# A change to a kernel

A Trainium2 kernel in raw Bass. Each change is traced through the code before it is run; then its result is given, and at the end why.

## The inputs

From the reference program:

~~~python
kernel_name = 'mk_dlrm_tower_d1_rec_r8_9929d6'
~~~

The reference program's inputs, by name, type and shape:

~~~text
dense_ctx: float32 [1024, 16]
ids: int32 [1024, 32]
tbl_0: float32 [12500, 32]
tbl_1: float32 [1250, 32]
tbl_2: float32 [125000, 32]
tbl_3: float32 [12500, 32]
tbl_4: float32 [12500, 32]
tbl_5: float32 [12500, 32]
tbl_6: float32 [1000, 32]
tbl_7: float32 [125000, 32]
tbl_8: float32 [125000, 32]
tbl_9: float32 [12500, 32]
tbl_10: float32 [1000, 32]
tbl_11: float32 [1000, 32]
tbl_12: float32 [1000, 32]
tbl_13: float32 [1000, 32]
tbl_14: float32 [1000, 32]
tbl_15: float32 [1250, 32]
tbl_16: float32 [125000, 32]
tbl_17: float32 [1250, 32]
tbl_18: float32 [1000, 32]
tbl_19: float32 [125000, 32]
tbl_20: float32 [125000, 32]
tbl_21: float32 [125000, 32]
tbl_22: float32 [1000, 32]
tbl_23: float32 [1250, 32]
tbl_24: float32 [1250, 32]
tbl_25: float32 [12500, 32]
tbl_26: float32 [1250, 32]
tbl_27: float32 [1250, 32]
tbl_28: float32 [1000, 32]
tbl_29: float32 [1000, 32]
tbl_30: float32 [1000, 32]
tbl_31: float32 [1250, 32]
W_top1: float32 [145, 512]
b_top1: float32 [512]
W_top2: float32 [512, 256]
b_top2: float32 [256]
W_top3: float32 [256, 1]
L0_rec_W0: float32 [128, 1024]
L0_rec_b0: float32 [128]
L0_rec_W1: float32 [128, 2048]
L0_rec_b1: float32 [128]
L0_rec_W2: float32 [1, 2048]
L0_rec_b2: float32 [1]
~~~

## The kernel

This version passes the check below.

~~~python
from contextlib import ExitStack
import concourse.bass as bass
from concourse import mybir
F32 = mybir.dt.float32
F32R = mybir.dt.float32r
I32 = mybir.dt.int32
ALU = mybir.AluOpType
ACT = mybir.ActivationFunctionType
AX_X = mybir.AxisListType.X
P = 128
BANK = 512
BATCH, FIELDS, DIM = 1024, 32, 32
HID = 64
CHUNK = 1024
ROWS = CHUNK // DIM
CHUNKS = BATCH * DIM // CHUNK
QUADS = P // FIELDS
PART = CHUNK // QUADS
GATHERS = PART // DIM
ROLLS = 4
H_ROLL = 16
UNROLL = 4
PAIR = 2
PAIRS0 = ROLLS // PAIR
PAIRS1 = ROLLS
RING = 3
SPLIT_RING = 2
PLAIN_U, PLAIN_B = (1,), 3
DENSE = 16
TOP1, TOP2 = 512, 256
M1, M2 = TOP1 // P, TOP2 // P
def x_shift(quad, b):
    return ROLLS * quad + b
def first0(c):
    return (c - 1) * (PAIRS0 + PAIRS1) + PAIRS0 if not isinstance(c, int) or c > 0 else 0
def first1(c):
    return c * (PAIRS0 + PAIRS1) + PAIRS0 + (0 if is_last(c) else PAIRS0)
def slot0(c):
    return first0(c) % RING if isinstance(c, int) else first0(1) % RING
def slot1(c):
    return first1(c) % RING if isinstance(c, int) else first1(1) % RING
def is_plain(u, b):
    return u in PLAIN_U and b == PLAIN_B
def splits_before(group, u, b):
    in_group = [not is_plain(v, k) for v in range(UNROLL) for k in range(PAIRS1)]
    return group * sum(in_group) + sum(in_group[:u * PAIRS1 + b])
def is_last(c):
    return isinstance(c, int) and c == CHUNKS - 1
def not_first(c, n=1):
    return not isinstance(c, int) or c >= n
assert (PAIRS0 + PAIRS1) % RING == 0 and PAIRS1 % SPLIT_RING == 0
def build_tower(nc, gather_ids, row_base, table, w0, w0_swapped, w1_whole, w1_split, w2, b0, b1, b2,
                dense_t, wt1a, wt1b, bt1, wt2, bt2, wt3, out):
    with ExitStack() as ctx:
        def sb(name, shape, dt=F32):
            return ctx.enter_context(nc.sbuf_tensor(name, shape, dt))
        def psum(name, cols):
            return ctx.enter_context(nc.psum_tensor(name, [P, cols], F32))
        def sem(name):
            return ctx.enter_context(nc.semaphore(name))
        x_dram = nc.dram_tensor("x_dram", [CHUNKS, 2, FIELDS, CHUNK], F32).ap()
        w0_sb = sb("w0_sb", [P, ROLLS, P])
        w16_sb = sb("w16_sb", [P, QUADS, P], F32R)
        w1_plain = sb("w1_plain", [P, PAIR, P])
        w1_sb = sb("w1_sb", [P, PAIRS1 * PAIR, P])
        w1_hi = sb("w1_hi", [P, PAIRS1 * PAIR, P], F32R)
        w1_lo = sb("w1_lo", [P, PAIRS1 * PAIR, P], F32R)
        w2_sb = sb("w2_sb", [P, QUADS, HID])
        b0_sb = sb("b0_sb", [P, 1])
        b1_sb = sb("b1_sb", [P, 1])
        b2_sb = sb("b2_sb", [P, 1])
        half_ones = sb("half_ones", [P, FIELDS])
        wt1a_sb = sb("wt1a_sb", [P, TOP1])
        wt1b_sb = sb("wt1b_sb", [P, TOP1])
        wt2_sb = sb("wt2_sb", [P, M1, TOP2])
        wt3_sb = sb("wt3_sb", [P, M2])
        bt1_sb = sb("bt1_sb", [P, M1])
        bt2_sb = sb("bt2_sb", [P, M2])
        ids_sb = sb("ids_sb", [P, CHUNKS * GATHERS], I32)
        base_sb = sb("base_sb", [P, UNROLL * GATHERS], I32)
        rows_sb = sb("rows_sb", [P, UNROLL * GATHERS], I32)
        table_warm = sb("table_warm", [P, 1])
        gathered = sb("gathered", [P, UNROLL, PART])
        x_part = sb("x_part", [P, 2, PART])
        x_part16 = sb("x_part16", [P, 2, PART])
        x_base = sb("x_base", [P, 2, CHUNK])
        x_roll = sb("x_roll", [P, 2, ROLLS, CHUNK])
        h_roll = sb("h_roll", [P, 2, ROLLS, CHUNK])
        raw16 = sb("raw16", [P, PART])
        hi16 = sb("hi16", [P, PART], F32R)
        lo16 = sb("lo16", [P, PART], F32R)
        prod = sb("prod", [P, RING, PAIR, CHUNK])
        raw = sb("raw", [P, PAIR, CHUNK])
        prod_hi = sb("prod_hi", [P, SPLIT_RING, PAIR, CHUNK], F32R)
        prod_lo = sb("prod_lo", [P, SPLIT_RING, PAIR, CHUNK], F32R)
        direct = sb("direct", [P, 2, CHUNK])
        h2 = sb("h2", [P, 2, BANK])
        h2v = sb("h2v", [P, UNROLL, BANK])
        z2_sb = sb("z2_sb", [P, BANK])
        z2_sum = sb("z2_sum", [P, CHUNKS // UNROLL * (BANK // DIM)])
        top_a = sb("top_a", [P, BATCH])
        top_b = sb("top_b", [P, BATCH])
        w0_swap = h2v[:, 0, :].rearrange("p (t n) -> p t n", n=P)
        w16_raw = h2v[:, 1, :].rearrange("p (t n) -> p t n", n=P)
        w1_raw = h2v[:, 2:4, :].rearrange("p a (t n) -> p (a t) n", n=P)
        w16_swap = z2_sb[:, :].rearrange("p (t n) -> p t n", n=P)
        w16_rest = h2[:, 0, :].rearrange("p (t n) -> p t n", n=P)
        mlp1 = h_roll[:, 0, :, :]
        mlp2 = x_roll[:, 0, 0:M2, :]
        y_sb = direct[0:1, 0, :]
        z0_ps = psum("z0_ps", CHUNK)
        z1_ps = psum("z1_ps", CHUNK)
        v_ps = psum("v_ps", BANK)
        z2_ps = psum("z2_ps", BANK)
        mlp_ps = psum("mlp_ps", 2 * BANK)
        mlp_banks = [t[:, k * BANK:(k + 1) * BANK] for t in (z0_ps, z1_ps, mlp_ps) for k in range(2)]
        ids_loaded = sem("ids_loaded")
        rows_made = sem("rows_made")
        gather_done = [sem(f"gather_done{u}") for u in range(UNROLL)]
        x_stored = [sem(f"x_stored{s}") for s in range(2)]
        x_base_loaded = [sem(f"x_base_loaded{s}") for s in range(2)]
        x_part_loaded = [sem(f"x_part_loaded{s}") for s in range(2)]
        x_roll_loaded = [[sem(f"x_roll_loaded{s}_{b}") for b in range(ROLLS)] for s in range(2)]
        w0_loaded = sem("w0_loaded")
        w1_loaded = sem("w1_loaded")
        biases_loaded = sem("biases_loaded")
        mlp_loaded = sem("mlp_loaded")
        w16_loaded = sem("w16_loaded")
        w0_ready = sem("w0_ready")
        w16_summed = sem("w16_summed")
        w16_hi_ready = sem("w16_hi_ready")
        w16_rest_ready = sem("w16_rest_ready")
        w16_rest_placed = sem("w16_rest_placed")
        w16_ready = sem("w16_ready")
        w1_hi_ready = sem("w1_hi_ready")
        w1_ready = sem("w1_ready")
        ones_zeroed = sem("ones_zeroed")
        ones_ready = sem("ones_ready")
        top_b_zeroed = sem("top_b_zeroed")
        raw16_ready = sem("raw16_ready")
        hi16_ready = sem("hi16_ready")
        lo16_ready = sem("lo16_ready")
        prod_ready = sem("prod_ready")
        prod_used = sem("prod_used")
        raw_ready = sem("raw_ready")
        hi_ready = sem("hi_ready")
        lo_ready = sem("lo_ready")
        split_used = sem("split_used")
        v_done = sem("v_done")
        z2_done = sem("z2_done")
        h1_ready = sem("h1_ready")
        h1_rolled = [[sem(f"h1_rolled{s}_{a}") for a in range(1, ROLLS)] for s in range(2)]
        direct0_ready = sem("direct0_ready")
        direct1_ready = sem("direct1_ready")
        h2_ready = sem("h2_ready")
        h2v_ready = sem("h2v_ready")
        direct_summed = sem("direct_summed")
        z2_relu = sem("z2_relu")
        z2_summed = sem("z2_summed")
        z2_row = sem("z2_row")
        mlp_done = sem("mlp_done")
        mlp_relu = sem("mlp_relu")
        y_ready = sem("y_ready")
        y_stored = sem("y_stored")
        def wait(eng, s, value):
            if not isinstance(value, int) or value > 0:
                eng.wait_ge(s, value)
        def settled(eng, value):
            return value if isinstance(value, int) else eng.snap(eng.to_reg(value))
        def over_chunks(eng, step):
            groups = CHUNKS // UNROLL
            for u in range(UNROLL):
                step(u, u, 0)
            with eng.Fori(1, groups - 1) as group:
                for u in range(UNROLL):
                    step(group * UNROLL + u, u, group)
            for u in range(UNROLL):
                step((groups - 1) * UNROLL + u, u, groups - 1)
        def rows_of_z2(eng, half):
            eng.wait_ge(z2_summed, CHUNKS // UNROLL)
            row = top_b[0:1, :].rearrange("p (g u h r) -> p u h g r", u=UNROLL, h=2, r=BANK // DIM)
            for u in range(UNROLL):
                p = FIELDS * u + half
                eng.dma_start(row[:, u, half, :, :], z2_sum[p:p + 1, :].rearrange("p (g r) -> p g r", r=BANK // DIM)
                              ).then_inc(z2_row, 16)
        block = ctx.enter_context(nc.Block())
        @block.gpsimd
        def _(pool):
            nc.gpsimd.memset(half_ones[:, :], 0.0).then_inc(ones_zeroed, 1)
            pool.wait_ge(ones_zeroed, 1)
            nc.gpsimd.memset(half_ones[0:HID, 0:1], 1.0).then_inc(ones_ready, 1)
            nc.gpsimd.memset(half_ones[HID:P, 1:2], 1.0).then_inc(ones_ready, 1)
            pool.wait_ge(ids_loaded, 32)
            pool.wait_ge(ones_ready, 2)
            def gather_group(group):
                cols = UNROLL * GATHERS
                made = settled(pool, group + 1)
                for u in range(UNROLL):
                    wait(pool, gather_done[u], 16 * GATHERS * group)
                    if not isinstance(group, int):
                        pool.wait_ge(x_stored[u % 2], 16 * (group * UNROLL + u - UNROLL - u % 2 + 2))
                nc.gpsimd.tensor_tensor(rows_sb[:, :], ids_sb[:, bass.ds(group * cols, cols)], base_sb[:, :],
                                        ALU.add).then_inc(rows_made, 1)
                pool.wait_ge(ids_loaded, 32)
                pool.wait_ge(rows_made, made)
                for u in range(UNROLL):
                    for g in range(GATHERS):
                        col = u * GATHERS + g
                        nc.gpsimd.indirect_dma_start(
                            gathered[:, u, g * DIM:(g + 1) * DIM], None, table,
                            bass.IndirectOffsetOnAxis(ap=rows_sb[:, col:col + 1], axis=0),
                        ).then_inc(gather_done[u], 16)
            gather_group(0)
            with pool.Fori(1, CHUNKS // UNROLL) as group:
                gather_group(group)
        @block.sync
        def _(sp):
            def store_x(c, u):
                at = c * (2 * FIELDS * CHUNK)
                sp.wait_ge(gather_done[u], 16 * GATHERS * ((c - u) // UNROLL + 1) if isinstance(c, int)
                           else (c - u) * (16 * GATHERS // UNROLL) + 16 * GATHERS)
                for copy in range(2):
                    to = bass.AP(x_dram.tensor, at + copy * (FIELDS * CHUNK),
                                 [[PART, QUADS], [CHUNK, FIELDS], [1, PART]])
                    sp.dma_start(to, gathered[:, u, :]).then_inc(x_stored[u % 2], 16)
            def load_x(c, u):
                s = u % 2
                at = c * (2 * FIELDS * CHUNK)
                reuses = not_first(c, 2)
                stored = settled(sp, 16 * (c - s + 2))
                if reuses:
                    before = settled(sp, c - 1)
                    products0_before = settled(sp, first0(c - 2) + PAIRS0)
                    products1_before = [settled(sp, first1(c - 2) + b + 1) for b in range(ROLLS)]
                sp.wait_ge(x_stored[s], stored)
                if reuses:
                    sp.wait_ge(v_done, before)
                    sp.wait_ge(raw16_ready, before)
                    sp.wait_ge(prod_ready, products0_before)
                sp.dma_start(x_base[:, s, :], bass.AP(x_dram.tensor, at, [[0, QUADS], [CHUNK, FIELDS], [1, CHUNK]])
                             ).then_inc(x_base_loaded[s], 16)
                for b in range(ROLLS):
                    if reuses:
                        sp.wait_ge(prod_ready, products1_before[b])
                    src = bass.AP(x_dram.tensor, at + x_shift(0, b) * CHUNK,
                                  [[x_shift(1, 0) * CHUNK, QUADS], [CHUNK, FIELDS], [1, CHUNK]])
                    sp.dma_start(x_roll[:, s, b, :], src).then_inc(x_roll_loaded[s][b], 16)
                    if b == PAIR - 1:
                        sp.dma_start(x_part[:, s, :], bass.AP(x_dram.tensor, at,
                                                              [[PART, QUADS], [CHUNK, FIELDS], [1, PART]])
                                     ).then_inc(x_part_loaded[s], 16)
                        sp.dma_start(x_part16[:, s, :], bass.AP(x_dram.tensor, at + FIELDS // 2 * CHUNK,
                                                                [[PART, QUADS], [CHUNK, FIELDS], [1, PART]])
                                     ).then_inc(x_part_loaded[s], 16)
            def step(c, u, group):
                store_x(c, u)
                load_x(c, u)
            sp.dma_start(ids_sb[:, :], gather_ids).then_inc(ids_loaded, 16)
            over_chunks(sp, step)
            sp.wait_ge(top_b_zeroed, 1)
            rows_of_z2(sp, 1)
        @block.vector
        def _(dve):
            nc.vector.memset(top_b[:, :], 0.0).then_inc(top_b_zeroed, 1)
            dve.wait_ge(w0_loaded, 32)
            nc.vector.tensor_tensor(w0_sb[:, :, :], w0_sb[:, :, :], w0_swap, ALU.add).then_inc(w0_ready, 1)
            dve.wait_ge(w16_loaded, 32)
            nc.vector.tensor_tensor(w16_raw, w16_raw, w16_swap, ALU.add).then_inc(w16_summed, 1)
            dve.wait_ge(w16_summed, 1)
            nc.vector.tensor_copy(w16_sb[:, :, :], w16_raw).then_inc(w16_hi_ready, 1)
            dve.wait_ge(w16_hi_ready, 1)
            nc.vector.tensor_tensor(w16_rest, w16_raw, w16_sb[:, :, :], ALU.subtract).then_inc(w16_rest_ready, 1)
            def twice(ap):
                return ap.unsqueeze(1).to_broadcast([P, PAIR, CHUNK])
            def whole(n, slot, in0, in1):
                wait(dve, prod_used, n - RING + 1)
                nc.vector.tensor_tensor(prod[:, slot % RING, :, :], in0, in1, ALU.mult).then_inc(prod_ready, 1)
            def products0(c, u):
                s = u % 2
                dve.wait_ge(x_part_loaded[s], (c - s + 2) * 16)
                wait(dve, lo16_ready, c)
                nc.vector.tensor_tensor(raw16[:, :], x_part[:, s, :], x_part16[:, s, :], ALU.mult
                                        ).then_inc(raw16_ready, 1)
                dve.wait_ge(x_base_loaded[s], (c - s + 2) * 8)
                for k in range(PAIRS0):
                    for b in range(k * PAIR, (k + 1) * PAIR):
                        dve.wait_ge(x_roll_loaded[s][b], (c - s + 2) * 8)
                    whole(first0(c) + k, slot0(c) + k, twice(x_base[:, s, :]), x_roll[:, s, k * PAIR:(k + 1) * PAIR, :])
                    if k == 0:
                        dve.wait_ge(hi16_ready, c + 1)
                        nc.vector.tensor_tensor(lo16[:, :], raw16[:, :], hi16[:, :], ALU.subtract
                                                ).then_inc(lo16_ready, 1)
            def split_product(c, u, group, b):
                for a in range(PAIR, ROLLS):
                    dve.wait_ge(h1_rolled[u % 2][a - 1], (c - u % 2 + 2) * 16)
                before_plain = is_plain(u, b - 1) if b else is_plain((u - 1) % UNROLL, PAIRS1 - 1)
                wait(dve, split_used if before_plain else lo_ready, c * PAIRS1 + b)
                nc.vector.tensor_tensor(raw[:, :, :], h_roll[:, u % 2, PAIR:2 * PAIR, :], twice(x_roll[:, u % 2, b, :]),
                                        ALU.mult).then_inc(lo_ready if is_plain(u, b) else raw_ready, 1)
            def split_rest(c, u, group, b):
                slot = b % SPLIT_RING
                if is_plain(u, b):
                    return
                dve.wait_ge(hi_ready, splits_before(group, u, b) + 1)
                nc.vector.tensor_tensor(prod_lo[:, slot, :, :], raw[:, :, :], prod_hi[:, slot, :, :],
                                        ALU.subtract).then_inc(lo_ready, 1)
            def layer2(c, u, group):
                dve.wait_ge(v_done, c + 1)
                dve.wait_ge(h2_ready, 2 * (c + 1))
                wait(dve, z2_done, group)
                nc.vector.tensor_tensor(h2v[:, u, :], v_ps[:, :], h2[:, u % 2, :], ALU.mult).then_inc(h2v_ready, 1)
            def sum_direct(c, u):
                dve.wait_ge(direct0_ready, c + 1)
                dve.wait_ge(direct1_ready, c + 1)
                nc.vector.tensor_reduce(top_a[:, bass.ds(c * ROWS, ROWS)],
                                        direct[:, u % 2, :].rearrange("p (r d) -> p r d", d=DIM),
                                        AX_X, ALU.add).then_inc(direct_summed, 1)
            def sum_z2(group):
                dve.wait_ge(z2_relu, group + 1)
                cols = BANK // DIM
                nc.vector.tensor_reduce(z2_sum[:, bass.ds(group * cols, cols)],
                                        z2_sb[:, :].rearrange("p (r d) -> p r d", d=DIM),
                                        AX_X, ALU.add).then_inc(z2_summed, 1)
            def step(c, u, group):
                s = u % 2
                if not is_last(c):
                    products0(c + 1, (u + 1) % UNROLL)
                dve.wait_ge(h1_ready, 2 * (c + 1))
                dve.wait_ge(h1_rolled[s][0], (c - s + 2) * 16)
                for b in range(ROLLS):
                    if not (isinstance(c, int) and c == b == 0):
                        split_product(c, u, group, b)
                    whole(first1(c) + b, slot1(c) + b, h_roll[:, s, 0:PAIR, :], twice(x_roll[:, s, b, :]))
                    if (isinstance(c, int) and c == b == 0):
                        split_product(c, u, group, b)
                    if b == 1 and not_first(c):
                        layer2(c - 1, (u - 1) % UNROLL, group if u else group - 1)
                        sum_direct(c - 1, (u - 1) % UNROLL)
                    if b == 2 and u == 1 and not_first(c, UNROLL):
                        sum_z2(group - 1)
                    split_rest(c, u, group, b)
            dve.wait_ge(w16_rest_placed, 16 * QUADS)
            nc.vector.tensor_copy(w16_sb[:, :, :], w16_raw).then_inc(w16_ready, 1)
            products0(0, 0)
            dve.wait_ge(w1_loaded, 64)
            nc.vector.tensor_copy(w1_hi[:, :, :], w1_raw).then_inc(w1_hi_ready, 1)
            dve.wait_ge(w1_hi_ready, 1)
            nc.vector.tensor_tensor(w1_lo[:, :, :], w1_raw, w1_hi[:, :, :], ALU.subtract).then_inc(w1_ready, 1)
            over_chunks(dve, step)
            layer2(CHUNKS - 1, UNROLL - 1, CHUNKS // UNROLL - 1)
            sum_direct(CHUNKS - 1, UNROLL - 1)
            sum_z2(CHUNKS // UNROLL - 1)
        @block.tensor
        def _(pe):
            def mm(*args, **kw):
                return nc.tensor.matmul(*args, **kw)
            def over_banks(ps, weights, tile, start=False, stop=False):
                for j in range(CHUNK // BANK):
                    cols = slice(j * BANK, (j + 1) * BANK)
                    last = mm(ps[:, cols], weights, tile[:, cols], start=start, stop=stop)
                return last
            def whole(ps, n, slot, weights, start=False, stop=False):
                pe.wait_ge(prod_ready, n + 1)
                over_banks(ps, weights[:, 0, :], prod[:, slot % RING, 0, :], start=start)
                return over_banks(ps, weights[:, 1, :], prod[:, slot % RING, 1, :], stop=stop).then_inc(prod_used, 1)
            def split(ps, c, u, b, stop=False):
                pe.wait_ge(lo_ready, c * PAIRS1 + b + 1)
                slot = b % SPLIT_RING
                for k in range(PAIR):
                    if is_plain(u, b):
                        last = over_banks(ps, w1_plain[:, k, :], raw[:, k, :],
                                          stop=stop and k == PAIR - 1)
                        continue
                    t = b * PAIR + k
                    over_banks(ps, w1_hi[:, t, :], prod_hi[:, slot, k, :])
                    over_banks(ps, w1_hi[:, t, :], prod_lo[:, slot, k, :])
                    last = over_banks(ps, w1_lo[:, t, :], prod_hi[:, slot, k, :], stop=stop and k == PAIR - 1)
                return last.then_inc(split_used, 1)
            def layer0(c, u):
                wait(pe, h1_ready, 2 * c)
                wait(pe, direct0_ready, c)
                whole(z0_ps, first0(c), slot0(c), w0_sb[:, 0:PAIR, :], start=True)
                pe.wait_ge(lo16_ready, c + 1)
                for q in range(QUADS):
                    for part in (hi16, lo16):
                        mm(z0_ps[:, q * PART:(q + 1) * PART], w16_sb[:, q, :], part[:, :], start=False, stop=False)
                for k in range(1, PAIRS0):
                    whole(z0_ps, first0(c) + k, slot0(c) + k, w0_sb[:, k * PAIR:(k + 1) * PAIR, :],
                          stop=k == PAIRS0 - 1)
            def layer2_v(c, u):
                wait(pe, h2v_ready, c)
                for q in range(QUADS):
                    half, at = divmod(q * PART, BANK)
                    last = mm(v_ps[half * HID:(half + 1) * HID, at:at + PART], w2_sb[:, q, :],
                              x_part[:, u % 2, :], start=True, stop=True)
                last.then_inc(v_done, 1)
            def layer2_sum(h2v_count, z2_relu_count):
                pe.wait_ge(h2v_ready, h2v_count)
                wait(pe, z2_relu, z2_relu_count)
                for u in range(UNROLL):
                    last = mm(z2_ps[FIELDS * u:FIELDS * (u + 1), :], half_ones[:, :], h2v[:, u, :],
                              start=True, stop=True)
                last.then_inc(z2_done, 1)
            def step(c, u, group):
                if not is_last(c):
                    layer0(c + 1, (u + 1) % UNROLL)
                wait(pe, h2_ready, 2 * c)
                wait(pe, direct1_ready, c)
                for b in range(ROLLS):
                    whole(z1_ps, first1(c) + b, slot1(c) + b, w1_sb[:, b * PAIR:(b + 1) * PAIR, :], start=b == 0)
                    split(z1_ps, c, u, b, stop=b == ROLLS - 1)
                    if b == 1:
                        layer2_v(c, u)
                    if b == 2 and u == 0 and not_first(c):
                        layer2_sum(c, group - 1)
            pe.wait_ge(w0_ready, 1)
            pe.wait_ge(w16_ready, 1)
            layer0(0, 0)
            pe.wait_ge(w1_ready, 1)
            pe.wait_ge(ones_ready, 2)
            over_chunks(pe, step)
            layer2_sum(CHUNKS, CHUNKS // UNROLL - 1)
            halves = BATCH // BANK
            banks = len(mlp_banks)
            def free_bank(n):
                wait(pe, mlp_relu, n - banks + 1)
                return mlp_banks[n % banks]
            def top1_a(n):
                j, m = divmod(n, M1)
                mm(free_bank(n), wt1a_sb[:, m * P:(m + 1) * P], top_a[:, j * BANK:(j + 1) * BANK],
                   start=True, stop=False)
            def top1_b(n):
                j, m = divmod(n, M1)
                mm(mlp_banks[n % banks], wt1b_sb[:, m * P:(m + 1) * P], top_b[:, j * BANK:(j + 1) * BANK],
                   start=False, stop=True).then_inc(mlp_done, 1)
            pe.wait_ge(mlp_loaded, 16 * 7)
            pe.wait_ge(direct_summed, CHUNKS)
            pe.wait_ge(h2_ready, 2 * CHUNKS)
            for n in range(banks):
                top1_a(n)
            pe.wait_ge(z2_row, 16 * 2 * UNROLL)
            for n in range(halves * M1):
                if n >= banks:
                    top1_a(n)
                top1_b(n)
            n = halves * M1
            for j in range(halves):
                pe.wait_ge(mlp_relu, (j + 1) * M1)
                for m in range(M2):
                    to = free_bank(n)
                    for k in range(M1):
                        last = mm(to, wt2_sb[:, k, m * P:(m + 1) * P],
                                  mlp1[:, k, j * BANK:(j + 1) * BANK], start=k == 0, stop=k == M1 - 1)
                    last.then_inc(mlp_done, 1)
                    n += 1
            for j in range(halves):
                pe.wait_ge(mlp_relu, halves * M1 + (j + 1) * M2)
                to = free_bank(n)
                for k in range(M2):
                    last = mm(to[0:1, :], wt3_sb[:, k:k + 1],
                              mlp2[:, k, j * BANK:(j + 1) * BANK], start=k == 0, stop=k == M2 - 1)
                last.then_inc(mlp_done, 1)
                n += 1
        @block.scalar
        def _(act):
            act.dma_start(base_sb[:, :], row_base).then_inc(ids_loaded, 16)
            act.dma_start(b0_sb[:, :], b0).then_inc(biases_loaded, 16)
            act.dma_start(w0_sb[:, :, :], w0[:, 0:ROLLS, :]).then_inc(w0_loaded, 16)
            act.dma_start(w0_swap, w0_swapped[:, 0:ROLLS, :]).then_inc(w0_loaded, 16)
            act.dma_start(w16_raw, w0[:, ROLLS:, :]).then_inc(w16_loaded, 16)
            act.dma_start(w16_swap, w0_swapped[:, ROLLS:, :]).then_inc(w16_loaded, 16)
            act.dma_start(b1_sb[:, :], b1).then_inc(biases_loaded, 16)
            act.dma_start(b2_sb[:, :], b2).then_inc(biases_loaded, 16)
            act.dma_start(w1_raw, w1_split).then_inc(w1_loaded, 16)
            act.dma_start(w1_sb[:, :, :], w1_whole).then_inc(w1_loaded, 16)
            act.dma_start(w1_plain[:, :, :], w1_split[:, PLAIN_B * PAIR:(PLAIN_B + 1) * PAIR, :]).then_inc(w1_loaded, 16)
            act.dma_start(w2_sb[:, :, :], w2).then_inc(w1_loaded, 16)
            act.dma_start(wt1a_sb[:, :], wt1a).then_inc(mlp_loaded, 16)
            act.dma_start(wt1b_sb[:, :], wt1b).then_inc(mlp_loaded, 16)
            act.dma_start(wt2_sb[:, :, :], wt2).then_inc(mlp_loaded, 16)
            act.dma_start(wt3_sb[:, :], wt3).then_inc(mlp_loaded, 16)
            act.dma_start(bt1_sb[:, :], bt1).then_inc(mlp_loaded, 16)
            act.dma_start(bt2_sb[:, :], bt2).then_inc(mlp_loaded, 16)
            act.wait_ge(top_b_zeroed, 1)
            act.dma_start(top_b[1:1 + DENSE, :], dense_t).then_inc(mlp_loaded, 16)
            def relu0(c, u):
                s = u % 2
                act.wait_ge(prod_used, first0(c) + PAIRS0)
                if not_first(c, 2):
                    act.wait_ge(prod_ready, first1(c - 2) + PAIRS1)
                for half in range(2):
                    nc.scalar.activation(h_roll[half * HID:(half + 1) * HID, s, 0, :], z0_ps[0:HID, :], ACT.Relu,
                                         bias=b0_sb[0:HID, :]).then_inc(h1_ready, 1)
                wait(act, direct_summed, c - 1)
                nc.scalar.activation(direct[0:HID, s, :], z0_ps[HID:P, :], ACT.Relu,
                                     bias=b0_sb[HID:P, :]).then_inc(direct0_ready, 1)
                act.wait_ge(h1_ready, 2 * (c + 1))
                for a in range(1, ROLLS):
                    r = H_ROLL * a
                    act.dma_start(h_roll[0:P - r, s, a, :], h_roll[r:P, s, 0, :]).then_inc(h1_rolled[s][a - 1], 16)
                    act.dma_start(h_roll[P - r:P, s, a, :], h_roll[0:r, s, 0, :]).then_inc(h1_rolled[s][a - 1], 16)
            def relu1(c, u):
                s = u % 2
                act.wait_ge(split_used, (c + 1) * PAIRS1)
                wait(act, h2v_ready, c - 1)
                for half in range(2):
                    nc.scalar.activation(h2[half * HID:(half + 1) * HID, s, :],
                                         z1_ps[0:HID, half * BANK:(half + 1) * BANK], ACT.Relu,
                                         bias=b1_sb[0:HID, :]).then_inc(h2_ready, 1)
                nc.scalar.activation(direct[HID:P, s, :], z1_ps[HID:P, :], ACT.Relu,
                                     bias=b1_sb[HID:P, :]).then_inc(direct1_ready, 1)
            def relu2(done, summed):
                act.wait_ge(z2_done, done)
                wait(act, z2_summed, summed)
                nc.scalar.activation(z2_sb[:, :], z2_ps[:, :], ACT.Relu, bias=b2_sb[:, :]).then_inc(z2_relu, 1)
            def round_products(c, u, group, b):
                if is_plain(u, b):
                    return
                act.wait_ge(raw_ready, splits_before(group, u, b) + 1)
                wait(act, split_used, c * PAIRS1 + b + 1 - SPLIT_RING)
                nc.scalar.copy(prod_hi[:, b % SPLIT_RING, :, :], raw[:, :, :]).then_inc(hi_ready, 1)
            def round_pairs16(c):
                act.wait_ge(raw16_ready, c + 1)
                if not_first(c):
                    act.wait_ge(prod_used, first0(c - 1) + PAIRS0)
                nc.scalar.copy(hi16[:, :], raw16[:, :]).then_inc(hi16_ready, 1)
            def step(c, u, group):
                if not is_last(c):
                    round_pairs16(c + 1)
                round_products(c, u, group, 0)
                if not_first(c):
                    relu1(c - 1, (u - 1) % UNROLL)
                round_products(c, u, group, 1)
                if not is_last(c):
                    relu0(c + 1, (u + 1) % UNROLL)
                round_products(c, u, group, 2)
                round_products(c, u, group, 3)
                if u == 0 and not_first(c):
                    relu2(group, group - 1)
            act.wait_ge(biases_loaded, 48)
            nc.scalar.activation(table_warm[:, :], b0_sb[:, :], ACT.Relu)
            act.wait_ge(w16_rest_ready, 1)
            for q in range(QUADS):
                rows = slice(q * FIELDS + FIELDS // 2, (q + 1) * FIELDS)
                act.dma_start(w16_raw[rows, q, :], w16_rest[rows, q, :]).then_inc(w16_rest_placed, 16)
            round_pairs16(0)
            relu0(0, 0)
            over_chunks(act, step)
            relu1(CHUNKS - 1, UNROLL - 1)
            relu2(CHUNKS // UNROLL, CHUNKS // UNROLL - 1)
            rows_of_z2(act, 0)
            act.wait_ge(mlp_loaded, 16 * 7)
            act.wait_ge(prod_ready, first1(CHUNKS - 1) + PAIRS1)
            n = 0
            halves = BATCH // BANK
            for j in range(halves):
                for m in range(M1):
                    act.wait_ge(mlp_done, n + 1)
                    nc.scalar.activation(mlp1[:, m, j * BANK:(j + 1) * BANK],
                                         mlp_banks[n % len(mlp_banks)], ACT.Relu,
                                         bias=bt1_sb[:, m:m + 1]).then_inc(mlp_relu, 1)
                    n += 1
            for j in range(halves):
                for m in range(M2):
                    act.wait_ge(mlp_done, n + 1)
                    nc.scalar.activation(mlp2[:, m, j * BANK:(j + 1) * BANK],
                                         mlp_banks[n % len(mlp_banks)], ACT.Relu,
                                         bias=bt2_sb[:, m:m + 1]).then_inc(mlp_relu, 1)
                    n += 1
            for j in range(halves):
                act.wait_ge(mlp_done, n + 1)
                nc.scalar.copy(y_sb[:, j * BANK:(j + 1) * BANK],
                               mlp_banks[n % len(mlp_banks)][0:1, :]).then_inc(y_ready, 1)
                n += 1
            act.wait_ge(y_ready, halves)
            act.dma_start(out.rearrange("b o -> o b"), y_sb[:, :]).then_inc(y_stored, 16)
            act.wait_ge(y_stored, 16)
def lay_out(inputs):
    import numpy as np
    a = {k: np.asarray(v) for k, v in inputs.items()}
    tables = [a[f"tbl_{f}"] for f in range(FIELDS)]
    first_row = np.cumsum([0] + [t.shape[0] for t in tables[:-1]]).astype(np.int32)
    r = np.arange(P)
    quad, i = r // FIELDS, r % FIELDS
    arrays = {"table": np.concatenate(tables, axis=0)}
    arrays["gather_ids"] = a["ids"].reshape(CHUNKS, QUADS, GATHERS, FIELDS).transpose(1, 3, 0, 2).reshape(P, -1)
    arrays["row_base"] = np.repeat(first_row[i][:, None], UNROLL * GATHERS, axis=1)
    w0 = a["L0_rec_W0"].reshape(P, FIELDS, FIELDS)
    w0_tiles = np.zeros((P, ROLLS + QUADS, P), w0.dtype)
    w0_swapped = np.zeros_like(w0_tiles)
    for b in range(ROLLS):
        j = (i + x_shift(quad, b)) % FIELDS
        w0_tiles[:, b, :] = w0[:, i, j].T
        keep = r[i != j]
        w0_swapped[keep, b, :] = w0[:, j[keep], i[keep]].T
    low = np.arange(FIELDS // 2)
    for q in range(QUADS):
        for rows in (q * FIELDS + low, q * FIELDS + low + FIELDS // 2):
            w0_tiles[rows, ROLLS + q, :] = w0[:, low, low + FIELDS // 2].T
            w0_swapped[rows, ROLLS + q, :] = w0[:, low + FIELDS // 2, low].T
    arrays["w0"], arrays["w0_swapped"] = w0_tiles, w0_swapped
    w1 = a["L0_rec_W1"].reshape(P, HID, FIELDS)
    for name, copies in (("w1_whole", range(0, PAIR)), ("w1_split", range(PAIR, ROLLS))):
        arrays[name] = np.stack([w1[:, (r + H_ROLL * k) % HID, (i + x_shift(quad, b)) % FIELDS].T
                                 for b in range(ROLLS) for k in copies], axis=1)
    w2 = a["L0_rec_W2"].reshape(HID, FIELDS)
    w2_tiles = np.zeros((P, QUADS, HID), w2.dtype)
    for q in range(QUADS):
        w2_tiles[q * FIELDS:(q + 1) * FIELDS, q, :] = w2.T
    arrays["w2"] = w2_tiles
    arrays["b0"], arrays["b1"] = a["L0_rec_b0"][:, None], a["L0_rec_b1"][:, None]
    arrays["b2"] = np.repeat(a["L0_rec_b2"][:, None], P, axis=0)
    arrays["dense_t"] = a["dense_ctx"].T
    arrays["wt1a"] = a["W_top1"][:P]
    arrays["wt1b"] = np.pad(a["W_top1"][P:], ((0, P - 1 - DENSE), (0, 0)))
    arrays["bt1"] = a["b_top1"].reshape(M1, P).T
    arrays["wt2"] = a["W_top2"].reshape(M1, P, TOP2).transpose(1, 0, 2)
    arrays["bt2"] = a["b_top2"].reshape(M2, P).T
    arrays["wt3"] = a["W_top3"].reshape(M2, P).T
    return {k: np.ascontiguousarray(v) for k, v in arrays.items()}
_ORDER = ["gather_ids", "row_base", "table", "w0", "w0_swapped", "w1_whole", "w1_split", "w2", "b0", "b1", "b2",
          "dense_t", "wt1a", "wt1b", "bt1", "wt2", "bt2", "wt3"]
def kernel(**inputs):
    import numpy as _np
    import concourse.bacc as _bacc
    from concourse import mybir as _mybir
    from concourse.bass_utils import run_bass_kernel_spmd as _run
    nc = _bacc.Bacc("TRN2", target_bir_lowering=False, num_devices=1)
    laid = lay_out(inputs)
    arrays, args = {}, []
    for name in _ORDER:
        arrays[f"in_{name}"] = laid[name]
        args.append(nc.dram_tensor(f"in_{name}", laid[name].shape, _mybir.dt.from_np(laid[name].dtype),
                                   kind="ExternalInput").ap())
    out = nc.dram_tensor("out_y", (BATCH, 1), _mybir.dt.from_np(_np.dtype("float32")), kind="ExternalOutput").ap()
    build_tower(nc, *args, out)
    r = _run(nc, [arrays], core_ids=[0])
    return r.results[0]["out_y"]
~~~

## The check

Each version is built for the chip and then run in the instruction-level simulator with its race detector on. The run must end, and the outputs must be finite and agree with the reference within bounds. A version can fail by a data race, a semaphore race, a deadlock, NaN or inf, wrong values, a read of memory that it has not written, or a refusal by the build. The simulator fills memory that was never written with NaN and refuses most reads of bytes that still belong to an earlier tile. The race detector takes semaphore waits and drains, with what follows from them, as order. Queue order serves between TensorE's matmuls and transposes, except in the row-tile case below; on another engine it does not order a compute instruction's write after an earlier compute instruction's read, whatever the distance. It also counts as data races, when nothing orders them, two engines on one PSUM bank and 32-partition quadrant, reads included; two matmuls from different row tiles of one tiling mode into one bank and quadrant; and two Pool instructions in which different Q7 cores both read or both write the same 16 partitions, the cores being counted from each operand's start partition. A wait on an engine's compute instruction covers its earlier compute instructions. Most reads of SBUF or PSUM bytes last written under another tensor's name are refused, padding included.

## Change 1, to the kernel above

~~~diff
--- before.py
+++ after.py
@@ -25,7 +25,7 @@
 PAIRS1 = ROLLS
 RING = 3
 SPLIT_RING = 2
-PLAIN_U, PLAIN_B = (1,), 3
+PLAIN_U, PLAIN_B = (2,), 3
 DENSE = 16
 TOP1, TOP2 = 512, 256
 M1, M2 = TOP1 // P, TOP2 // P
@@ -333,12 +333,13 @@
                     whole(first1(c) + b, slot1(c) + b, h_roll[:, s, 0:PAIR, :], twice(x_roll[:, s, b, :]))
                     if (isinstance(c, int) and c == b == 0):
                         split_product(c, u, group, b)
+                    split_rest(c, u, group, b)
                     if b == 1 and not_first(c):
                         layer2(c - 1, (u - 1) % UNROLL, group if u else group - 1)
+                    if b == 2 and not_first(c):
                         sum_direct(c - 1, (u - 1) % UNROLL)
-                    if b == 2 and u == 1 and not_first(c, UNROLL):
+                    if b == 3 and u == 1 and not_first(c, UNROLL):
                         sum_z2(group - 1)
-                    split_rest(c, u, group, b)
             dve.wait_ge(w16_rest_placed, 16 * QUADS)
             nc.vector.tensor_copy(w16_sb[:, :, :], w16_raw).then_inc(w16_ready, 1)
             products0(0, 0)
~~~

### Trace

1. The hunks, in order.
   - Constants: `PLAIN_U` goes from (1,) to (2,). This touches `is_plain`, `splits_before`, the `raw_ready`/`hi_ready`/`lo_ready` counts, and `before_plain`.
   - DVE `step`: `split_rest` moves from the end of the b iteration to just after `whole`. `layer2(c-1)` stays at b == 1. `sum_direct(c-1)` moves from b == 1 to b == 2. `sum_z2` moves from b == 2 to b == 3. Semaphores touched include `hi_ready`, `lo_ready`, `direct_summed`, `z2_summed`; buffers include `direct`, `top_a`, `z2_sb`, `z2_sum`, `raw`, `prod_hi`, `prod_lo`.

2. Do the counts stay consistent with the plain product at u = 2, b = 3? `in_group` still holds 15 true entries. For u = 1, b = 2 in group 0, `splits_before` = 4 + 2 = 6. For u = 3, b = 0 it is 11, matching 4 + 4 + 3 increments of `raw_ready`. The plain product increments `lo_ready` directly, so that semaphore still gets one per (c, b).

3. Is `raw` protected after the new plain product? At u = 3, b = 0, `before_plain` evaluates `is_plain(2, 3)`, which is true, so DVE waits `split_used` >= 4c. That covers PE's read of `raw`. At u = 2, b = 0 it now waits `lo_ready` >= 4c, whose last increment follows DVE's `hi_ready` wait, hence ACT's copy. `w1_plain` is loaded from `PLAIN_B` alone, which is unchanged. Slot 1 of the split ring is merely skipped, and ACT's `split_used` wait counts every b. The first hunk holds.

4. Step 0 on DVE: `not_first(0)` is false, so even `split_rest` keeps its place. Its wait is `hi_ready` >= b + 1. ACT step 0 runs `round_pairs16(1)`, round 0, round 1, `relu0(1)`, round 2, round 3. `relu0(1)` has `wait(act, direct_summed, 0)`, which emits nothing. Its wait on another engine, `prod_used` >= first0(1) + 2, is met by PE `layer0(1)`, fed by `products0(1)` at the start of DVE step 0. Step 0 completes.

5. Step 1 on DVE, b = 0 and b = 1. `split_rest` at b = 1 needs `hi_ready` >= 6. ACT step 1 runs `round_pairs16(2)`, round 0, `relu1(0)`, round 1. `relu1(0)` waits `split_used` >= 4, which PE reaches once DVE step 0 is finished. So `hi_ready` reaches 6. `layer2(0)` then needs `v_done` >= 1 and `h2_ready` >= 2, both available.

6. Step 1, b = 2. DVE issues `split_product`, `whole`, then the moved `split_rest(1, 1, 0, 2)`, whose line is `dve.wait_ge(hi_ready, splits_before(group, u, b) + 1)`, i.e. `hi_ready` >= 7. Only after it comes `sum_direct(0, 0)`, which would raise `direct_summed` to 1.

7. Who gives the seventh `hi_ready`? Four come from chunk 0 and two from chunk 1 at b = 0, 1; the next is `round_products(c, u, group, 2)` of ACT step 1. On ACT this stands after `relu0(c + 1, ...)`, here `relu0(2, 2)`. Inside it stands `wait(act, direct_summed, c - 1)` = `direct_summed` >= 1. Nothing else increments `direct_summed`: the only source is `sum_direct`.

8. Can either queue pass its wait? Each engine has its own instruction stream, and the Trainium skill's TensorE page gives ACT and DVE as strict FIFO. ACT therefore stands before `direct` is written for chunk 2, waiting for DVE; DVE stands at `hi_ready` >= 7, waiting for ACT. The ring is closed. In the old order `sum_direct(0)` at b = 1 came after only `hi_ready` >= 5 had been required, so it released `relu0(2)`.

9. The remaining place, `sum_z2` at u = 1, b = 3: `relu2(group, ...)` is issued at u = 0 and its next use waits `z2_summed` >= group - 1, four chunks later. `layer2_sum` on PE likewise waits `z2_relu` only one group later. The delay by one b adds no cycle.

10. Weighing. Up to the block, no new access lacks an order: the moved `split_rest` keeps its `hi_ready` wait, and `direct` slot 0 is not rewritten. The cycle between `direct_summed` >= 1 and `hi_ready` >= 7 is fixed by queue order at chunk 1 on every schedule. The forecast is that the run stops there with ACT and DVE waiting on each other.

Verdict before the run: it deadlocks (chance of passing: 2 in 100).

### Result

The version deadlocked.

~~~text
DeadlockException: Deadlock detected!
simulate(): machine quiescent with 42 timeline(s) still parked — deadlock:
  core 0 I-177: parked on SemWait { wait: SyncWait { sync_type: semaphore, id: 106, ant_name: Some("x_stored0"), wait_mode: sem_ge_reg, wait_value: None, wait_reg: Some("Pool_tmp_173") }, receive_overhead_ns: 8 }
  core 0 I-1785: parked on SemWait { wait: SyncWait { sync_type: semaphore, id: 143, ant_name: Some("lo_ready"), wait_mode: sem_ge_imm, wait_value: Some(7), wait_reg: None }, receive_overhead_ns: 29 }
~~~

## Trying a fix

Steps 6 to 8 found it. The parked `lo_ready` 7 is PE at chunk 1, b = 2, short of the blocked `split_rest`; `x_stored0` is Pool downstream. `sum_direct` must precede `split_rest` at b = 2; dropping its new condition returns it to b = 1.

~~~diff
--- before.py
+++ after.py
@@ -337,5 +337,4 @@
                     if b == 1 and not_first(c):
                         layer2(c - 1, (u - 1) % UNROLL, group if u else group - 1)
-                    if b == 2 and not_first(c):
                         sum_direct(c - 1, (u - 1) % UNROLL)
                     if b == 3 and u == 1 and not_first(c, UNROLL):
~~~

At b = 1, `split_rest` needs only ACT's second rounding, which stands before `relu0(c + 1)`; `sum_direct(c - 1)` then supplies `direct_summed` >= c before DVE asks for the third. `layer2` and `sum_direct` use results of `relu1(c - 1)`, also earlier on ACT. The plain product at `PLAIN_U` 2 and the later `sum_z2`, both first run in full now, keep their counts and waits. A hidden race or value error there is the remaining, small risk. Chance of passing: 94 in 100.

The patched version passed the check.

The run confirms that the patched version ends with values inside the bounds and no race reported; it was not run on a chip. The patch cures the fault and adds no wait. It gives up only the move of `sum_direct` to b == 2. `PLAIN_U` at (2,), the earlier `split_rest` and `sum_z2` at b == 3 stay, but no run tested any of them alone. No other place needs mending.

## Why change 1 failed

An engine that issues in order can make no increment that stands behind an unmet wait, so two engines that each wait for an increment behind the other's wait stop for good. This comes from the code's waits and in-order issue; the Trainium skill's page "Debugging Trainium Hangs" names unsatisfiable semaphore waits as a cause. Before the change, `sum_direct` at b == 1 stood ahead of the third `split_rest`. A chip would hang too (not run).

The trace in hindsight. The forecast was right, and steps 6 to 8 decided it. Recounted: `splits_before` at u = 1, b = 2 is 4 + 2 = 6; at u = 3, b = 0 it is 4 + 4 + 3 = 11; the old order had required `hi_ready` >= 5 before `sum_direct(0, 0)`. The parked `lo_ready` 7 agrees with the stop at chunk 1, b = 2; the two printed lines do not show the waits of ACT and DVE themselves, which follow from the code. It ended too early to test steps 3 and 9, on the plain product and the `sum_z2` delay. The patched version keeps both the plain product and the `sum_z2` delay and passes, which agrees with those steps. No step rested on left-out lines.

To carry over. When an instruction whose increment another engine waits for is moved later on an in-order engine, list the waits it now stands behind, and check whether an engine that must satisfy them first waits, directly or through other engines, for that instruction's own increment.
